# A change to a kernel

A Trainium2 kernel in raw Bass. Each change is traced through the code before it is run; then its result is given, and at the end why.

## The inputs

From the reference program:

~~~python
kernel_name = 'mk_seq_postln_d2_jaxref_r8_5e0c7b'
~~~

The reference program's inputs, by name, type and shape:

~~~text
L0_attn_x: float32 [4, 512, 256]
L0_attn_q_kernel: float32 [256, 256]
L0_attn_k_kernel: float32 [256, 64]
L0_attn_v_kernel: float32 [256, 64]
L0_attn_out_kernel: float32 [256, 256]
L0_ffn_w_gating: float32 [2, 256, 1024]
L0_ffn_w_linear: float32 [1024, 256]
L1_attn_Wq: float32 [256, 1024]
L1_attn_Wk: float32 [256, 1024]
L1_attn_Wv: float32 [256, 2048]
L1_attn_Wg: float32 [256, 2048]
L1_attn_Ws: float32 [256, 1024]
L1_attn_Wo: float32 [2048, 256]
L1_attn_g_norm_weight: float32 [128]
L1_ffn_SU_ug: float32 [256]
L1_ffn_SU_dp: float32 [1024]
L1_ffn_Wscale_ug: float32 [2048]
L1_ffn_Wscale_dp: float32 [256]
L1_ffn_W_up: float32 [1024, 256]
L1_ffn_W_gate: float32 [1024, 256]
L1_ffn_W_down: float32 [256, 1024]
~~~

## The kernel

This version passes the check below. Parts that the changes do not touch are left out, as marked.

~~~python
import numpy as np
import concourse.bass as bass
from concourse import mybir
from contextlib import ExitStack
BATCH, T, C = 4, 512, 256
TOK = 128
NCH = T // TOK
KT = C // 128
HEADS, KV, HD = 16, 4, 16
QK = C + KV * HD
QKV = C + 2 * KV * HD
FF = 1024
FT = FF // 128
H1, DK, DV = 16, 64, 128
PAIRS = H1 // 2
QKS, VG = 3 * 128, 4 * 128
LN_EPS, RMS_EPS, GNORM_EPS = 1e-5, 1e-6, 1e-5
CLAMP = 32.0
W_SCALE = 256.0
def build_program(nc, a, out):
    f32, f16, bf16, f8 = mybir.dt.float32, mybir.dt.float16, mybir.dt.bfloat16, mybir.dt.float8e4
    i32, u16 = mybir.dt.int32, mybir.dt.uint16
    MAGIC = 1.5 * 2.0 ** 20
    MAGIC_B16 = 1.5 * 2.0 ** 4
    ALU, ACT, AX = mybir.AluOpType, mybir.ActivationFunctionType, mybir.AxisListType
    ctx = ExitStack()
    with ctx:
        def sb(name, shape, dt=f32):
            return ctx.enter_context(nc.sbuf_tensor(name + "_sb", shape, dt))
        def sem(name):
            return ctx.enter_context(nc.semaphore(name))
# ... lines 32 to 39 left out
        w_out1 = sb("w_out1", [128, H1, C])
# ... lines 41 to 48 left out
        A_WORDS, B_WORDS = 16384, 25650
        region_a = sb("region_a", [128, A_WORDS])
        region_b = sb("region_b", [128, B_WORDS])
        at = [0]
        def view(words, pattern=None, **kw):
            v = region_b[:, at[0]:at[0] + words]
            at[0] += words
            assert at[0] <= B_WORDS
            return v.rearrange(pattern, **kw) if pattern else v
# ... lines 58 to 93 left out
        x_b16 = view(NCH * C // 2).bitcast(bf16).rearrange("p (c n) -> p c n", c=NCH)
        xt_b16 = view(KT * T // 2).bitcast(bf16).rearrange("p (k t) -> p k t", k=KT)
        gate_b16 = view(T).bitcast(bf16).rearrange("p (s t) -> p s t", s=2)
        gelu_g = view(T).bitcast(bf16).rearrange("p (s t) -> p s t", s=2)
        up_b16 = view(T).bitcast(bf16).rearrange("p (s t) -> p s t", s=2)
        hid = view(FT * T // 2).bitcast(bf16)
        hid_magic = view(T).bitcast(bf16)
        hid_sum = view(T).bitcast(bf16)
        hid_r = view(BATCH * FT * T // 2).bitcast(bf16)
        W_PART = KT * PAIRS * (QKS + VG) // BATCH
        w_hi, w_lo = (region_a[:, n * 2 * W_PART:(n + 1) * 2 * W_PART].bitcast(f16) for n in range(2))
        w1_raw = w_out1[:, :, :].rearrange("p h n -> p (h n)")[:, 0:W_PART]
        at[0] = 0
        ot = view(H1 * T, "p (h t) -> p h t", h=H1)
        spare = KT * PAIRS * (QKS + VG)
        xt_hi, xt_lo = (region_a[:, spare + n * T:spare + (n + 1) * T].bitcast(f16).rearrange("p (k t) -> p k t", k=KT)
                        for n in range(2))
        og = region_a[:, spare + KT * T:A_WORDS].rearrange("p (c h d) -> p c h d", c=NCH, h=2)
        qz, kt_, et, v1, gs = [], [], [], [], []
        for _ in range(2):
            qz.append(view(2 * T, "p (h t) -> p h t", h=2))
# ... lines 115 to 140 left out
        def view_a(words, k=None):
            v = region_a[:, at_a[0]:at_a[0] + words]
            at_a[0] += words
            return v.rearrange("p (k n) -> p k n", k=k) if k else v
# ... lines 145 to 153 left out
        ps = ctx.enter_context(nc.psum_tensor("ps", [128, 8, 512], f32))
        names = """consts_loaded w0_loaded ident_cast
            xt0_loaded qkv_done ssq_done var_done rstd_done v_copied qn_done ropeparts_done rope_done
            hi_done copies_done lo_done q4t_placed kz_placed q4t_copied kzt_copied pads_done kz_zeroed
            v_staged scores_done exp_done probs_free enc_copied enc_turned rden_done enc_done
            ff0_loaded w_magic_ready w_sum_ready w_raw_used enc_staged enc0_turned enc0_t_ready out0_done
            res_ready bn_ready moments_ready ln_var_ready ln_rstd_ready ln_ready
            x_magic_ready x_sum_ready x_b16_ready xb_turned xt_b16_ready gate0_done up0_done gate0_rounded up0_rounded gelu_ready hid_ready
            exp2_ready magic_ready hid_sum_ready hid_r_ready down0_done
            w1_loaded w1_scaled w1_hi_ready w1_split wo_loaded gnorm_folded xs_staged x_turned xt_ready xt_lo_ready
            q_done k_done s_done vg_done q_ready k_ready s_clipped e_ready vg_read gate_ready
            a_done a_masked k_turned e_turned ktok_ready etok_ready csum_ready cinv_ready
            dv_done dk_done statek_ready statev_ready ok_done okn_ready ok_turned top_ready shifted_ready
            pv_ready total_ready pv_turned pc_ready b_done b_masked o_done ssq1_ready total2_ready var1_ready
            gain_ready og_ready og_turned ot_ready wo_done
            w2_loaded wu_done wu_scaled wd_done wd_stage x4_staged x4_turned xt4_ready gate1_done up1_done silu_ready
            hid1_ready down1_done out_stored""".split()
        S = {n: sem(n) for n in names}
        (consts_loaded, w0_loaded, ident_cast, xt0_loaded, qkv_done, ssq_done, var_done, rstd_done, v_copied,
         qn_done, ropeparts_done, rope_done, hi_done, copies_done, lo_done, q4t_placed, kz_placed, q4t_copied,
         kzt_copied, pads_done, kz_zeroed, v_staged, scores_done, exp_done, probs_free, enc_copied,
         enc_turned, rden_done, enc_done, ff0_loaded, w_magic_ready, w_sum_ready, w_raw_used, enc_staged,
         enc0_turned, enc0_t_ready, out0_done, res_ready, bn_ready, moments_ready, ln_var_ready,
         ln_rstd_ready, ln_ready, x_magic_ready, x_sum_ready, x_b16_ready, xb_turned, xt_b16_ready,
         gate0_done, up0_done, gate0_rounded, up0_rounded, gelu_ready, hid_ready, exp2_ready, magic_ready,
         hid_sum_ready, hid_r_ready, down0_done, w1_loaded, w1_scaled, w1_hi_ready, w1_split, wo_loaded,
         gnorm_folded, xs_staged, x_turned, xt_ready, xt_lo_ready, q_done, k_done, s_done, vg_done, q_ready,
         k_ready, s_clipped, e_ready, vg_read, gate_ready, a_done, a_masked, k_turned, e_turned, ktok_ready,
         etok_ready, csum_ready, cinv_ready, dv_done, dk_done, statek_ready, statev_ready, ok_done, okn_ready,
         ok_turned, top_ready, shifted_ready, pv_ready, total_ready, pv_turned, pc_ready, b_done, b_masked,
         o_done, ssq1_ready, total2_ready, var1_ready, gain_ready, og_ready, og_turned, ot_ready, wo_done,
         w2_loaded, wu_done, wu_scaled, wd_done, wd_stage, x4_staged, x4_turned, xt4_ready, gate1_done,
         up1_done, silu_ready, hid1_ready, down1_done, out_stored) = [S[n] for n in names]
        UNITS = BATCH * KV
        PAIRSTEPS = 2 * NCH
        PRIMED = (qkv_done, enc0_turned, x_turned, s_done, lo_done, copies_done, kz_placed, hid_ready,
                  gate_ready, hid1_ready, rstd_done, hi_done, enc_turned, ln_ready, e_ready,
                  cinv_ready, pc_ready, total2_ready, var1_ready, kzt_copied, q4t_copied, enc_copied,
                  enc_done, xt_b16_ready, res_ready, up0_rounded, b_masked, ot_ready, og_ready)
        def primed(count):
            return count + 1
        TAIL, FRONT = 0, 1
        def ln_power(pool, n, s=TAIL):
            pool.wait_ge(ln_var_ready, n + 1)
            nc.gpsimd.tensor_tensor(ln_rstd[:, s], ln_var[:, s], half[:, 0:NCH], ALU.pow).then_inc(ln_rstd_ready, 1)
        def layer_norm_steps(dve, n, dst, s=TAIL):
            def statistics():
                dve.wait_ge(res_ready, primed(n + 1))
                for c in range(NCH):
                    last = nc.vector.bn_stats(bn[:, s, c, :], res[s][:, c, :])
                last.then_inc(bn_ready, 1)
            def variance():
                dve.wait_ge(bn_ready, n + 1)
                nc.vector.memset(wait_carrier[:, :], 0.0)
                for c in range(NCH):
                    last = nc.vector.bn_aggr(moments[:, s, c, :], bn[:, s, c, :])
                last.then_inc(moments_ready, 1)
                dve.wait_ge(moments_ready, n + 1)
                nc.vector.tensor_scalar(ln_var[:, s].unsqueeze(2), moments[:, s, :, 1:2], LN_EPS, None,
                                        ALU.add).then_inc(ln_var_ready, 1)
            def normalise():
                dve.wait_ge(ln_rstd_ready, n + 1)
                for c in range(NCH):
                    last = nc.vector.tensor_scalar(dst[:, c, :], res[s][:, c, :], moments[:, s, c, 0:1], ln_rstd[:, s, c:c + 1],
                                                   ALU.subtract, ALU.mult)
                last.then_inc(ln_ready, 1)
            return [statistics, variance, normalise]
        def layer_norm(dve, n, dst):
            for step in layer_norm_steps(dve, n, dst):
                step()
        def batch_of(tile, b):
            return tile[:, b] if isinstance(b, int) else tile[:, bass.ds(b, 1)].rearrange("p a c n -> p (a c) n")
        block = ctx.enter_context(nc.Block())
        @block.sync
        def _(sp):
# ... lines 229 to 237 left out
            for n in range(3):
                if n:
                    sp.wait_ge(w_raw_used, 2 * n)
                sp.dma_start(w_raw, a["w_ff0"][n]).then_inc(ff0_loaded, 16)
            def stage_enc(b):
                sp.wait_ge(enc0_turned, primed(b))
                for k in range(KV):
                    sp.dma_start(enc_now[:, :, k * 64:(k + 1) * 64],
                                 enc_all[:, bass.ds(b * KV + k, 1)].rearrange("p k c n -> p (k c) n")).then_inc(enc_staged, 16)
            sp.wait_ge(enc_done, primed(UNITS))
            for b in range(BATCH):
                stage_enc(b)
                if b:
                    sp.wait_ge(w1_split, b)
                sp.dma_start(w1_raw, a["w_all"][b]).then_inc(w1_loaded, 16)
            sp.wait_ge(w1_split, BATCH)
            sp.dma_start(w_out1[:, :, :], a["w_out1"]).then_inc(wo_loaded, 16)
            sp.dma_start(gnorm[:, :], a["gnorm"]).then_inc(wo_loaded, 16)
            sp.wait_ge(ln_ready, primed(2 * BATCH))
            with sp.Fori(0, BATCH) as b:
                sp.wait_ge(x_turned, primed(b))
                sp.dma_start(xs[:, :, :].rearrange("p c n -> p (c n)"),
                             x[:, bass.ds(b, 1)].rearrange("p a c n -> p (a c n)")).then_inc(xs_staged, 16)
            sp.wait_ge(vg_done, BATCH * PAIRS * NCH)
            for dst, src in ((wu_raw, a["w_ug"]), (wd_raw, a["w_down"]), (su_ug, a["su_ug"]), (su_dp, a["su_dp"]),
                             (ws_ug, a["ws_ug"]), (ws_dp, a["ws_dp"])):
                sp.dma_start(dst, src).then_inc(w2_loaded, 16)
            def stage_x4(b):
                sp.dma_start(xs[:, :, :].rearrange("p c n -> p (c n)"),
                             x[:, bass.ds(b, 1)].rearrange("p a c n -> p (a c n)")).then_inc(x4_staged, 16)
            def store(b):
                sp.wait_ge(ln_ready, primed(3 * BATCH + b + 1))
                sp.dma_start(out[:, bass.ds(b, 1)], x[:, bass.ds(b, 1)]).then_inc(out_stored, 16)
            sp.wait_ge(x_turned, primed(BATCH))
            sp.wait_ge(ln_ready, primed(2 * BATCH + 1))
            stage_x4(0)
            sp.wait_ge(ln_ready, primed(3 * BATCH))
            with sp.Fori(0, BATCH - 1) as b:
                sp.wait_ge(x4_turned, b + 1)
                stage_x4(b + 1)
                store(b)
            store(BATCH - 1)
            sp.wait_ge(out_stored, 16 * BATCH)
        @block.gpsimd
        def _(pool):
# ... lines 283 to 287 left out
            nc.gpsimd.memset(v_all[:, :, :, :, 17:32], 0.0)
            nc.gpsimd.memset(kz, 0.0).then_inc(pads_done, 1)
            pool.wait_ge(pads_done, 1)
            nc.gpsimd.memset(v_now, 0.0).then_inc(probs_free, 2)
            pool.wait_ge(probs_free, 2)
            with pool.Fori(0, BATCH) as b:
                pool.wait_ge(var_done, b + 1)
                nc.gpsimd.tensor_tensor(rstd0, var0, half[:, :].rearrange("p (k c) -> p k c", k=2),
                                        ALU.pow).then_inc(rstd_done, 1)
            v_flat = v_all.rearrange("p b k c d -> p (b k) c d")
            with pool.Fori(0, UNITS) as u:
                pool.wait_ge(v_copied, BATCH)
                pool.wait_ge(probs_free, u * NCH + 2)
                nc.gpsimd.tensor_tensor(v_now, v_flat[:, bass.ds(u, 1)].rearrange("p a c d -> p (a c) d"),
                                        zeros[:, :].rearrange("p (c d) -> p c d", c=NCH), ALU.add).then_inc(v_staged, 1)
            def round_x(b):
                pool.wait_ge(x_magic_ready, 2 * b + 2)
                nc.gpsimd.tensor_tensor(x_sum, batch_of(x, b).rearrange("p c n -> p (c n)"), x_magic, ALU.add).then_inc(x_sum_ready, 1)
                pool.wait_ge(x_sum_ready, b + 1)
                nc.gpsimd.tensor_tensor(x_b16.rearrange("p c n -> p (c n)"), x_sum, x_magic,
                                        ALU.subtract).then_inc(x_b16_ready, 1)
            def split_low(b):
                pool.wait_ge(w1_hi_ready, b + 1)
                hi, lo = ((w[:, b * W_PART:(b + 1) * W_PART] if isinstance(b, int) else w[:, bass.ds(b * W_PART, W_PART)])
                          for w in (w_hi, w_lo))
                nc.gpsimd.tensor_tensor(lo, w1_raw, hi, ALU.subtract).then_inc(w1_split, 1)
            ln_power(pool, 0, FRONT)
            round_x(0)
            ln_power(pool, 1, FRONT)
            round_x(1)
            split_low(0)
            with pool.Fori(1, BATCH - 1) as b:
                ln_power(pool, b * 2, FRONT)
                ln_power(pool, b * 2 + 1)
                round_x(b + 1)
# ... lines 323 to 325 left out
            ln_power(pool, 2 * BATCH - 1)
            pool.wait_ge(wo_loaded, 2 * 16)
            nc.gpsimd.tensor_scalar(w_out1[:, :, :], w_out1[:, :, :], gnorm[:, :], 0.5 / W_SCALE, ALU.mult,
                                    ALU.mult).then_inc(gnorm_folded, 1)
            pool.wait_ge(ln_ready, primed(2 * BATCH))
            nc.gpsimd.memset(qz[0], 0.0)
            nc.gpsimd.memset(qz[1], 0.0)
            nc.gpsimd.memset(pcz, 0.0).then_inc(pads_done, 1)
            with pool.Fori(0, BATCH) as b:
                def gain_power(it):
                    pool.wait_ge(var1_ready, primed(it + 1))
                    nc.gpsimd.tensor_tensor(gain, var1, half[:, :], ALU.pow).then_inc(gain_ready, 1)
                with pool.Fori(0, PAIRS) as p:
                    gain_power(b * PAIRS + p)
# ... lines 340 to 343 left out
        def _(act):
            act.wait_ge(pads_done, 1)
            def act_squares(b):
                for c in range(NCH):
                    act.wait_ge(qkv_done, primed(b * NCH + (c + 1)))
                    nc.scalar.activation(squares[:, c, 0:C], ps[:, c, 0:C], ACT.Square, accum_out=ssq0[:, 0, c:c + 1])
                    last = nc.scalar.activation(squares[:, c, C:QK], ps[:, c, C:QK], ACT.Square,
                                                accum_out=ssq0[:, 1, c:c + 1])
                    last.then_inc(ssq_done, 1)
                last = nc.scalar.copy(v_all[:, bass.ds(b, 1), :, :, 0:16].rearrange("p a k c d -> p c (a k) d"),
                                      ps[:, 0:4, QK:QKV].rearrange("p c (k d) -> p c k d", d=HD))
                last.then_inc(v_copied, 1)
            def act_high_parts(b):
                act.wait_ge(rope_done, b + 1)
                act.wait_ge(kz_placed, primed(b * NCH))
                qv = rope_a[:, :, 0:C].rearrange("p c (h d) -> p c h d", d=HD)
                kv = rope_a[:, :, C:QK].rearrange("p c (k d) -> p c k d", d=HD)
                nc.scalar.copy(q4[:, :, :, 0, :], qv)
                nc.scalar.copy(kz[:, :, :, 0, :], kv).then_inc(hi_done, 1)
                nc.scalar.copy(q4[:, :, :, 1, :], qv)
                for z in (2, 12, 14):
                    last = nc.scalar.copy(kz[:, :, :, z, :], kv)
                last.then_inc(copies_done, 1)
                for c in range(NCH):
                    act.wait_ge(q4t_placed, b * NCH + (c + 1))
                    q4t_b = q4t[:, bass.ds(b, 1)]
                    nc.scalar.copy(q4t_b[:, :, :, c * TOK:(c + 1) * TOK].rearrange("p a h t -> p (a h) t"),
                                   ps[:, 4 + c, :].bitcast(f16).rearrange("p (h t) -> p h t", h=8)).then_inc(q4t_copied, 1)
            act_squares(0)
            with act.Fori(0, BATCH - 1) as b:
                act_squares(b + 1)
                act_high_parts(b)
            act_high_parts(BATCH - 1)
            with act.Fori(0, UNITS) as u:
                for k in range(PAIRSTEPS):
                    act.wait_ge(scores_done, u * PAIRSTEPS + (k + 1))
                    act.wait_ge(probs_free, u * NCH + (k // 2 + 1))
                    nc.scalar.activation(probs[:, k % 4], ps[:, 2 * (k % 2):2 * (k % 2) + 2, :], ACT.Exp).then_inc(exp_done, 1)
            def act_enc_t(b):
                act.wait_ge(enc0_turned, primed(b + 1))
                nc.scalar.copy(enc_t, ps[:, 0:2, :]).then_inc(enc0_t_ready, 1)
            def act_xt_b16(b):
                act.wait_ge(xb_turned, b + 1)
                nc.scalar.copy(xt_b16.rearrange("p k t -> p (k t)"), ps[:, 0, :].bitcast(bf16)).then_inc(xt_b16_ready, 1)
            def act_ffn0(b, more=True):
                for m in range(FT):
                    act.wait_ge(gate0_done, b * FT + (m + 1))
                    act.wait_ge(hid_ready, primed(b * FT + max(m - 1, 0)))
                    nc.scalar.copy(gate_b16[:, m % 2], ps[:, 4 + 2 * (m % 2), :]).then_inc(gate0_rounded, 1)
                    act.wait_ge(up0_done, b * FT + (m + 1))
                    nc.scalar.copy(up_b16[:, m % 2], ps[:, 5 + 2 * (m % 2), :]).then_inc(up0_rounded, 1)
                    act.wait_ge(gate0_rounded, b * FT + (m + 1))
                    nc.scalar.activation(gelu_g[:, m % 2], gate_b16[:, m % 2], ACT.Gelu_apprx_tanh).then_inc(gelu_ready, 1)
                    if m == 1 and more:
                        act_enc_t(b + 1)
                    if m == 3:
                        act.wait_ge(w1_loaded, b * 16 + 16)
                        nc.scalar.activation(w1_raw, w1_raw, ACT.Copy, scale=W_SCALE).then_inc(w1_scaled, 1)
                    if m == 5:
                        act.wait_ge(w1_scaled, b + 1)
                        nc.scalar.copy(w_hi[:, b * W_PART:(b + 1) * W_PART] if isinstance(b, int)
                                       else w_hi[:, bass.ds(b * W_PART, W_PART)], w1_raw).then_inc(w1_hi_ready, 1)
                if more:
                    act_xt_b16(b + 1)
            act_enc_t(0)
            act_xt_b16(0)
            with act.Fori(0, BATCH - 1) as b:
                act_ffn0(b)
            act_ffn0(BATCH - 1, more=False)
            act.wait_ge(pads_done, 2)
            def act_turn_x(b):
                act.wait_ge(x_turned, primed(b + 1))
                nc.scalar.copy(xt_hi, ps[:, 0:2, :]).then_inc(xt_ready, 1)
            def act_project_steps(it, j):
                def queries():
                    act.wait_ge(q_done, it + 1)
                    nc.scalar.activation(qz[j][0:64, 0, :], ps[0:64, 0, :], ACT.Copy, scale=DK ** -0.5 / W_SCALE)
                    nc.scalar.activation(qz[j][64:128, 1, :], ps[64:128, 0, :], ACT.Copy,
                                         scale=DK ** -0.5 / W_SCALE).then_inc(q_ready, 1)
                def gates():
                    act.wait_ge(s_clipped, it + 1)
                    nc.scalar.activation(et[j], clipped, ACT.Exp, scale=1 / W_SCALE).then_inc(e_ready, 1)
                def values(c):
                    def f():
                        act.wait_ge(vg_done, it * NCH + (c + 1))
                        act.wait_ge(gate_ready, primed(it * NCH + max(c - 1, 0)))
                        nc.scalar.activation(v1[j][:, c, :], ps[:, c % 2, 0:256], ACT.Copy, scale=1 / W_SCALE)
                        nc.scalar.activation(tanh_g[:, c % 2], ps[:, c % 2, 256:512], ACT.Tanh,
                                             scale=0.5 / W_SCALE).then_inc(vg_read, 1)
                    return f
                return [queries, gates] + [values(c) for c in range(NCH)]
            def act_keep_o(it, p):
                act.wait_ge(og_turned, it + 1)
                for h in range(2):
                    last = nc.scalar.copy(ot[:, bass.ds(p * 2 + h, 1), :], ps[:, 1 + 4 * h:2 + 4 * h, :])
                last.then_inc(ot_ready, 1)
            def act_pair(it, p, nxt, before, turn_x=None):
                act.wait_ge(k_turned, it + 1)
                nc.scalar.copy(ktok.rearrange("p c n -> p (c n)"), ps[:, 4, 0:3 * 128]).then_inc(ktok_ready, 1)
                if turn_x:
                    turn_x()
# ... lines 445 to 479 left out
            def act_xt4(b):
                act.wait_ge(x4_turned, b + 1)
                nc.scalar.copy(xt4, ps[:, 0:2, :]).then_inc(xt4_ready, 1)
            def act_ffn1(b, more=True):
                for m in range(FT):
                    act.wait_ge(gate1_done, b * FT + (m + 1))
                    act.wait_ge(hid1_ready, primed(b * FT + max(m - 1, 0)))
                    nc.scalar.activation(silu_g[:, m % 2], ps[:, 4 + 2 * (m % 2), :], ACT.Silu,
                                         scale=ws_ug[:, FT + m:FT + m + 1]).then_inc(silu_ready, 1)
                if more:
                    act_xt4(b + 1)
# ... lines 491 to 495 left out
        def _(dve):
# ... lines 497 to 504 left out
            def variance0(b):
                dve.wait_ge(ssq_done, b * NCH + NCH)
                dve.wait_ge(rstd_done, primed(b))
                nc.vector.tensor_scalar(var0[:, 0], ssq0[:, 0], 16.0 / C, 16.0 * RMS_EPS, ALU.mult, ALU.add)
                nc.vector.tensor_scalar(var0[:, 1], ssq0[:, 1], 1.0 / 64, RMS_EPS, ALU.mult,
                                        ALU.add).then_inc(var_done, 1)
            def norm_and_rotate(b):
                dve.wait_ge(rstd_done, primed(b + 1))
                dve.wait_ge(v_copied, b + 1)
                nc.vector.tensor_tensor(qkn[:, :, 0:C], ps[:, 0:4, 0:C],
                                        rstd0[:, 0].unsqueeze(2).to_broadcast([128, NCH, C]), ALU.mult)
                nc.vector.tensor_tensor(qkn[:, :, C:QK], ps[:, 0:4, C:QK],
                                        rstd0[:, 1].unsqueeze(2).to_broadcast([128, NCH, 64]),
                                        ALU.mult).then_inc(qn_done, 1)
                dve.wait_ge(qn_done, b + 1)
                dve.wait_ge(lo_done, primed(b))
                dve.wait_ge(copies_done, primed(b))
                nc.vector.tensor_tensor(ra_h, qkn_h, cos_t.unsqueeze(2).to_broadcast([128, NCH, QK // HD, HD]), ALU.mult)
                nc.vector.tensor_tensor(rb_h[:, :, :, 0:hs], qkn_h[:, :, :, hs:HD],
                                        sin_t[:, :, 0:hs].unsqueeze(2).to_broadcast([128, NCH, QK // HD, hs]), ALU.mult)
                nc.vector.tensor_tensor(rb_h[:, :, :, hs:HD], qkn_h[:, :, :, 0:hs],
                                        sin_t[:, :, hs:HD].unsqueeze(2).to_broadcast([128, NCH, QK // HD, hs]),
                                        ALU.mult).then_inc(ropeparts_done, 1)
                dve.wait_ge(ropeparts_done, b + 1)
                nc.vector.tensor_tensor(rope_a, rope_a, rope_b, ALU.add).then_inc(rope_done, 1)
            def low_parts(b):
                dve.wait_ge(hi_done, primed(b + 1))
                qv = rope_a[:, :, 0:C].rearrange("p c (h d) -> p c h d", d=HD)
                kv = rope_a[:, :, C:QK].rearrange("p c (k d) -> p c k d", d=HD)
                for z in (2, 3):
                    nc.vector.tensor_tensor(q4[:, :, :, z, :], qv, q4[:, :, :, 0, :], ALU.subtract)
                for z in (1, 3, 13, 15):
                    last = nc.vector.tensor_tensor(kz[:, :, :, z, :], kv, kz[:, :, :, 0, :], ALU.subtract)
                last.then_inc(lo_done, 1)
            def keep_keys(b):
                for c in range(NCH):
                    dve.wait_ge(kz_placed, primed(b * NCH + (c + 1)))
                    kzt_b = kzt[:, bass.ds(b, 1)]
                    nc.vector.tensor_copy(kzt_b[:, :, :, :, c * TOK:(c + 1) * TOK].rearrange("p a k z t -> p (a k z) t"),
                                          ps[:, 4 + c, :].bitcast(f16).rearrange("p (h t) -> p h t", h=8)).then_inc(kzt_copied, 1)
            variance0(0)
            norm_and_rotate(0)
            variance0(1)
            low_parts(0)
            with dve.Fori(1, BATCH - 1) as b:
                norm_and_rotate(b)
                keep_keys(b - 1)
                variance0(b + 1)
                low_parts(b)
            norm_and_rotate(BATCH - 1)
            keep_keys(BATCH - 2)
            low_parts(BATCH - 1)
            keep_keys(BATCH - 1)
            def round_weights(n):
                dst = (w_ff0[:, 0, :], w_ff0[:, 1, :], w_lin0.rearrange("p k n -> p (k n)"))[n // 2]
                w = slice((n % 2) * 1024, (n % 2 + 1) * 1024)
                dve.wait_ge(ff0_loaded, 16 * (n // 2) + 16)
                if n:
# ... lines 563 to 569 left out
                dve.wait_ge(w_sum_ready, n + 1)
                nc.vector.tensor_tensor(dst[:, w], w_sum, w_magic, ALU.subtract).then_inc(w_raw_used, 1)
            def dve_unit(u):
                dve.wait_ge(probs_free, u * NCH + (NCH + 2))
# ... lines 574 to 592 left out
                def residual():
                    dve.wait_ge(out0_done, b + 1)
                    dve.wait_ge(ln_ready, primed(norms))
                    nc.vector.tensor_tensor(res[FRONT], x_b, ps[:, 0:2, :].rearrange("p s (c n) -> p (s c) n", c=2),
                                            ALU.add).then_inc(res_ready, 1)
                def power_of_two():
                    dve.wait_ge(ln_ready, primed(n + 1))
                    nc.vector.tensor_scalar(x_magic.bitcast(i32), x_flat.bitcast(i32), 0x7F800000, None,
                                            ALU.bitwise_and).then_inc(x_magic_ready, 1)
                def magic_number():
                    dve.wait_ge(x_magic_ready, magic + 1)
                    nc.vector.tensor_scalar(x_magic, x_magic, 2.0 ** -6, MAGIC, ALU.max, ALU.mult).then_inc(x_magic_ready, 1)
                return [residual] + layer_norm_steps(dve, n, x_b, FRONT) + [power_of_two, magic_number]
            def tail_steps(b, n, norms):
                def residual():
                    dve.wait_ge(down0_done, b + 1)
                    dve.wait_ge(ln_ready, primed(norms))
                    nc.vector.tensor_tensor(res[TAIL], batch_of(x, b), ps[:, 2:4, :].rearrange("p s (c n) -> p (s c) n", c=2),
                                            ALU.add).then_inc(res_ready, 1)
                return [residual] + layer_norm_steps(dve, n, batch_of(x, b))
# ... lines 613 to 650 left out
            def dve_turn_x(b):
                dve.wait_ge(xt_ready, b + 1)
                nc.vector.tensor_tensor(xt_lo, ps[:, 0:2, :], xt_hi, ALU.subtract).then_inc(xt_lo_ready, 1)
            def dve_project_steps(it, j):
                def keys():
                    dve.wait_ge(k_done, it + 1)
                    nc.vector.tensor_scalar(kt_[j], ps[:, 1, :], 1 / W_SCALE, None, ALU.mult).then_inc(k_ready, 1)
                def clip():
                    dve.wait_ge(s_done, primed(it + 1))
                    dve.wait_ge(e_ready, primed(it))
                    nc.vector.tensor_scalar(clipped, ps[:, 0, :], CLAMP * W_SCALE, -CLAMP * W_SCALE, ALU.min, ALU.max).then_inc(s_clipped, 1)
                def gate(c):
                    def f():
                        dve.wait_ge(vg_read, it * NCH + (c + 1))
                        nc.vector.scalar_tensor_tensor(gs[j][:, c, :], tanh_g[:, c % 2], 1.0, ps[:, c % 2, 256:512],
                                                       ALU.add, ALU.mult).then_inc(gate_ready, 1)
                    return f
                return [keys, clip] + [gate(c) for c in range(NCH)]
            mask_all = mask[:, :].unsqueeze(1).to_broadcast([128, 2 * NCH, TOK])
            def running_sum(it, j):
                dve.wait_ge(e_ready, primed(it + 1))
                dve.wait_ge(cinv_ready, primed(it))
                nc.vector.tensor_tensor_scan(csum, et[j], et[j], 0.0, ALU.add, ALU.bypass).then_inc(csum_ready, 1)
                dve.wait_ge(csum_ready, it + 1)
                dve.wait_ge(pc_ready, primed(it))
                nc.vector.reciprocal(cinv, csum).then_inc(cinv_ready, 1)
            def norm_and_gate(it, j):
                dve.wait_ge(gain_ready, it + 1)
                for c in range(NCH):
                    for h in range(2):
                        g = 2 * c + h
                        last = nc.vector.scalar_tensor_tensor(og[:, c, h, :], ps[:, 6 + c // 2, (g % 4) * DV:(g % 4 + 1) * DV],
                                                              gain[:, g:g + 1], gs[j][:, c, h * DV:(h + 1) * DV],
                                                              ALU.mult, ALU.mult)
                last.then_inc(og_ready, 1)
# ... lines 686 to 780 left out
                def butterfly(n, r, src, dst):
                    def f():
                        dve.wait_ge(wd_stage, n + 1)
                        sv, dv = (w.rearrange("p (a z r) n -> p a z (r n)", z=2, r=r) for w in (src, dst))
                        nc.vector.tensor_tensor(dv[:, :, 0], sv[:, :, 0], sv[:, :, 1], ALU.add)
                        nc.vector.tensor_tensor(dv[:, :, 1], sv[:, :, 0], sv[:, :, 1], ALU.subtract).then_inc(wd_stage, 1)
                    return f
                def scale_rows():
                    dve.wait_ge(wd_stage, 4)
                    nc.vector.scalar_tensor_tensor(wd_a, wd_b, FF ** -0.5, su_dp.unsqueeze(2).to_broadcast([128, FT, C]),
                                                   ALU.mult, ALU.mult).then_inc(wd_stage, 1)
                def scale_columns():
                    dve.wait_ge(wd_stage, 5)
                    nc.vector.tensor_tensor(w_dn, wd_a, ws_dp.unsqueeze(1).to_broadcast([128, FT, C]),
                                            ALU.mult).then_inc(wd_stage, 1)
                return [butterfly(0, 1, wd_a, wd_b), butterfly(1, 2, wd_b, wd_a), butterfly(2, 4, wd_a, wd_b),
                        scale_rows, scale_columns]
            def tail1_steps(b):
                def residual():
                    dve.wait_ge(down1_done, b + 1)
                    dve.wait_ge(ln_ready, primed(3 * BATCH + b))
                    nc.vector.tensor_tensor(res[TAIL], batch_of(x, b), ps[:, 2:4, :].rearrange("p s (c n) -> p (s c) n", c=2),
                                            ALU.add).then_inc(res_ready, 1)
                return [residual] + layer_norm_steps(dve, 3 * BATCH + b, batch_of(x, b))
            def dve_ffn1(b, between):
                for m in range(FT):
                    dve.wait_ge(silu_ready, b * FT + (m + 1))
                    dve.wait_ge(up1_done, b * FT + (m + 1))
                    nc.vector.scalar_tensor_tensor(hid1[:, m, :], ps[:, 5 + 2 * (m % 2), :], ws_ug[:, m:m + 1],
                                                   silu_g[:, m % 2], ALU.mult, ALU.mult).then_inc(hid1_ready, 1)
                    if m < len(between):
                        between[m]()
# ... lines 813 to 818 left out
        def _(pe):
            pe.wait_ge(ident_cast, 1)
            pe.wait_ge(w0_loaded, 4 * 16)
            def project_qkv(b):
                pe.wait_ge(xt0_loaded, b * 16 + 16)
                for c in range(NCH):
                    for k in range(KT):
                        last = nc.tensor.matmul(ps[:, c, 0:QKV], xt0[:, k, c * TOK:(c + 1) * TOK], w_qkv[:, k, :],
                                                start=(k == 0), stop=(k == KT - 1))
                    last.then_inc(qkv_done, 1)
# ... lines 829 to 856 left out
            def scores(u, k):
                sc, j = k // 2, k % 2
                for z in range(2):
                    last = nc.tensor.matmul(ps[:, 2 * (k % 2) + z, :], kzf[:, bass.ds(u * 1024 + (z * T + sc * TOK), TOK)],
                                            q4f[:, bass.ds(u * 1024 + j * T, T)], start=True, stop=True)
                last.then_inc(scores_done, 1)
            def turn_enc(u):
                pe.wait_ge(enc_copied, primed(u + 1))
                pe.wait_ge(enc_done, primed(u))
                for c in range(NCH):
                    last = nc.tensor.transpose(ps[:, 5, c * TOK:(c + 1) * TOK], enc_sb[:, c * TOK:(c + 1) * TOK], ident[:, :])
                last.then_inc(enc_turned, 1)
# ... lines 869 to 894 left out
            def turn_enc_now(b):
                pe.wait_ge(enc_staged, b * (16 * KV) + 16 * KV)
                for k in range(KT):
                    for c in range(NCH):
                        last = nc.tensor.transpose(ps[:, k, c * TOK:(c + 1) * TOK], enc_now[:, c, k * 128:(k + 1) * 128],
                                                   ident[:, :])
                last.then_inc(enc0_turned, 1)
            def project_out0(b):
                pe.wait_ge(enc0_t_ready, b + 1)
                for c in range(NCH):
                    for k in range(KT):
                        last = nc.tensor.matmul(ps[:, c // 2, (c % 2) * C:(c % 2 + 1) * C],
                                                enc_t[:, k, c * TOK:(c + 1) * TOK], w_out0[:, k, :],
                                                start=(k == 0), stop=(k == KT - 1))
                last.then_inc(out0_done, 1)
            def turn_x_b16(b):
                pe.wait_ge(x_b16_ready, b + 1)
                for k in range(KT):
                    for c in range(NCH):
                        last = nc.tensor.transpose(ps[:, 0, :].bitcast(bf16)[:, k * T + c * TOK:k * T + (c + 1) * TOK],
                                                   x_b16[:, c, k * 128:(k + 1) * 128], identb[:, :])
                last.then_inc(xb_turned, 1)
                pe.wait_ge(xt_b16_ready, primed(b + 1))
            def down0(b, norms=None):
                pe.wait_ge(hid_r_ready, (b + 1) * (FT // 2))
                if norms:
                    pe.wait_ge(res_ready, primed(norms))
                for c in range(NCH):
                    for k in range(FT):
                        at_k = k * T + c * TOK
                        w = (hid_r[:, b * FT * T + at_k:b * FT * T + at_k + TOK] if isinstance(b, int)
                             else hid_r[:, bass.ds(b * (FT * T) + at_k, TOK)])
                        last = nc.tensor.matmul(ps[:, 2 + c // 2, (c % 2) * C:(c % 2 + 1) * C], w, w_lin0[:, k, :],
                                                start=(k == 0), stop=(k == FT - 1))
                last.then_inc(down0_done, 1)
            def pe_ffn0(b, before=True, more=True):
                for m in range(FT):
                    pe.wait_ge(up0_rounded, primed(b * FT + max(m - 1, 0)))
                    for g, done in ((0, gate0_done), (1, up0_done)):
                        for k in range(KT):
                            last = nc.tensor.matmul(ps[:, 4 + 2 * (m % 2) + g, :],
                                                    w_ff0[:, k, g * FF + m * 128:g * FF + (m + 1) * 128], xt_b16[:, k, :],
                                                    start=(k == 0), stop=(k == KT - 1))
                        last.then_inc(done, 1)
                    if m == 1:
                        if more:
                            turn_enc_now(b + 1)
                        if before:
                            down0(b - 1)
                    if m == 2 and more:
                        project_out0(b + 1)
                if more:
                    turn_x_b16(b + 1)
            turn_enc_now(0)
            project_out0(0)
            turn_x_b16(0)
            pe_ffn0(0, before=False)
            with pe.Fori(1, BATCH - 1) as b:
                pe_ffn0(b)
            pe_ffn0(BATCH - 1, more=False)
            down0(BATCH - 1, 2 * BATCH - 1)
            pe.wait_ge(pads_done, 2)
            pe.wait_ge(w1_split, BATCH)
            def turn_x(b):
                pe.wait_ge(xs_staged, b * 16 + 16)
                pe.wait_ge(gate_ready, primed(b * (PAIRS * NCH)))
                for k in range(KT):
                    for c in range(NCH):
                        last = nc.tensor.transpose(ps[:, k, c * TOK:(c + 1) * TOK], xs[:, c, k * 128:(k + 1) * 128], ident[:, :])
                last.then_inc(x_turned, 1)
                pe.wait_ge(xt_ready, b + 1)
                pe.wait_ge(xt_lo_ready, b + 1)
            products = [(k, w, xp) for k in range(KT) for w, xp in ((w_hi, xt_hi), (w_lo, xt_hi), (w_hi, xt_lo))]
            def columns_of(w, k, p, first, n):
                return w[:, bass.ds(p * (QKS + VG) + (k * PAIRS * (QKS + VG) + first), n)]
            def pe_project_steps(it, p, j, turned=False):
                def project(bank, n, free, done):
                    def f():
                        free()
                        for i, (k, w, xp) in enumerate(products):
                            last = nc.tensor.matmul(ps[:, bank, :], columns_of(w, k, p, n * 128, 128), xp[:, k, :],
                                                    start=(i == 0), stop=(i == len(products) - 1))
                        last.then_inc(done, 1)
                    return f
                def values(c):
                    def f():
                        if c == 0:
                            pe.wait_ge(s_clipped, it + 1)
                        elif c == 1:
                            pe.wait_ge(k_ready, it + 1)
                            if turned:
                                pe.wait_ge(ot_ready, primed(it - 1))
                        else:
                            pe.wait_ge(gate_ready, primed(it * NCH + (c - 1)))
                        for i, (k, w, xp) in enumerate(products):
                            last = nc.tensor.matmul(ps[:, c % 2, :], xp[:, k, c * TOK:(c + 1) * TOK],
                                                    columns_of(w, k, p, QKS, VG), start=(i == 0), stop=(i == len(products) - 1))
                        last.then_inc(vg_done, 1)
                    return f
                return [project(0, 0, lambda: pe.wait_ge(gate_ready, primed(it * NCH)), q_done),
                        project(1, 1, lambda: None, k_done),
                        project(0, 2, lambda: pe.wait_ge(q_ready, it + 1), s_done)] + [values(c) for c in range(NCH)]
            def turn_o(it):
                pe.wait_ge(og_ready, primed(it + 1))
                for h in range(2):
                    for c in range(NCH):
                        last = nc.tensor.transpose(ps[:, 1 + 4 * h, c * TOK:(c + 1) * TOK], og[:, c, h, :], ident[:, :])
                last.then_inc(og_turned, 1)
# ... lines 1003 to 1085 left out
                def place(c, h):
                    return ps[:, 6 + c // 2, ((c % 2) * 2 + h) * DV:((c % 2) * 2 + h + 1) * DV]
# ... lines 1088 to 1098 left out
                def heads(first, end):
                    for h in range(first, end):
                        for c in range(NCH):
                            last = nc.tensor.matmul(ps[:, 2 + c // 2, (c % 2) * C:(c % 2 + 1) * C],
                                                    ot[:, h, c * TOK:(c + 1) * TOK], w_out1[:, h, :],
                                                    start=(h == 0 and c % 2 == 0), stop=(h == H1 - 1 and c % 2 == 1))
                    return last
# ... lines 1106 to 1147 left out
            def turn_x4(b):
                pe.wait_ge(x4_staged, b * 16 + 16)
                for k in range(KT):
                    for c in range(NCH):
                        last = nc.tensor.transpose(ps[:, k, c * TOK:(c + 1) * TOK], xs[:, c, k * 128:(k + 1) * 128], ident[:, :])
                last.then_inc(x4_turned, 1)
            def pe_ffn1(b, more=True):
# ... lines 1155 to 1167 left out
                for k in range(FT):
# ... lines 1169 to 1172 left out
                    for c in range(NCH):
                        last = nc.tensor.matmul(ps[:, 2 + c // 2, (c % 2) * C:(c % 2 + 1) * C],
                                                hid1[:, k, c * TOK:(c + 1) * TOK], w_dn[:, k, :],
                                                start=(k == 0 and c % 2 == 0), stop=(k == FT - 1 and c % 2 == 1))
                last.then_inc(down1_done, 1)
            pe.wait_ge(wu_scaled, 2)
            turn_x4(0)
            pe.wait_ge(wd_stage, 1)
            with pe.Fori(0, BATCH - 1) as b:
                pe_ffn1(b)
            pe_ffn1(BATCH - 1, more=False)
def kernel(**inputs):
# ... lines 1185 to 1188 left out
    def rows(m):
        return np.ascontiguousarray(m.reshape(-1, 128, m.shape[-1]).transpose(1, 0, 2))
    def columns(v):
        return np.ascontiguousarray(v.reshape(-1, 128).T)
# ... lines 1193 to 1203 left out
        "su_dp": columns(w["L1_ffn_SU_dp"]),
        "ws_ug": columns(w["L1_ffn_Wscale_ug"]),
        "ws_dp": np.broadcast_to(w["L1_ffn_Wscale_dp"], (128, C)),
    }
    gating = w["L0_ffn_w_gating"].transpose(1, 0, 2).reshape(KT, 128, 2 * FF)
    a["w_ff0"] = np.stack([gating[0], gating[1], rows(w["L0_ffn_w_linear"]).reshape(128, FT * C)])
    heads = [("L1_attn_Wq", 2 * DK), ("L1_attn_Wk", 2 * DK), ("L1_attn_Ws", 2 * DK), ("L1_attn_Wv", 2 * DV),
             ("L1_attn_Wg", 2 * DV)]
    w_all = np.concatenate([w[n].reshape(KT, 128, PAIRS, d) for n, d in heads], 3).transpose(1, 0, 2, 3)
    a["w_all"] = w_all.reshape(128, BATCH, -1).transpose(1, 0, 2)
    a["ident"] = np.eye(128, dtype=f32)
    a["mask"] = np.triu(np.ones((128, 128), f32))
    h = np.ones((1, 1), f32)
    while len(h) < 128:
        h = np.block([[h, h], [h, -h]])
    a["had"] = np.stack([h, -h], 1)
    inv_freq = f32(1) / f32(10000) ** (np.arange(0, HD, 2, dtype=f32) / f32(HD))
    angle = np.arange(T, dtype=f32)[:, None] * inv_freq[None, :]
    for n, t in (("cos", [np.cos(angle), np.cos(angle)]), ("sin", [-np.sin(angle), np.sin(angle)])):
# ... lines 1223 to 1225 left out
    for n, v in a.items():
        v = np.ascontiguousarray(v)
        arrays[f"in_{n}"] = v
        views[n] = nc.dram_tensor(f"in_{n}", v.shape, mybir.dt.from_np(v.dtype), kind="ExternalInput").ap()
    out = nc.dram_tensor("out_x", (128, BATCH, NCH, C), mybir.dt.float32, kind="ExternalOutput").ap()
# ... lines 1231 to 1234 left out
~~~

## The check

Each version is built for the chip and then run in the instruction-level simulator with its race detector on. The run must end, and the outputs must be finite and agree with the reference within bounds. A version can fail by a data race, a semaphore race, a deadlock, NaN or inf, wrong values, a read of memory that it has not written, or a refusal by the build. The simulator fills memory that was never written with NaN and refuses most reads of bytes that still belong to an earlier tile.

## Change 1, to the kernel above

~~~diff
--- before.py
+++ after.py
@@ -100,9 +100,11 @@
         hid_magic = view(T).bitcast(bf16)
         hid_sum = view(T).bitcast(bf16)
         hid_r = view(BATCH * FT * T // 2).bitcast(bf16)
-        W_PART = KT * PAIRS * (QKS + VG) // BATCH
-        w_hi, w_lo = (region_a[:, n * 2 * W_PART:(n + 1) * 2 * W_PART].bitcast(f16) for n in range(2))
-        w1_raw = w_out1[:, :, :].rearrange("p h n -> p (h n)")[:, 0:W_PART]
+        W_ALL = KT * PAIRS * (QKS + VG)
+        PARTS = 2 * BATCH
+        W_PART = W_ALL // PARTS
+        w_hi, w_lo = (region_a[:, n * (W_ALL // 2):(n + 1) * (W_ALL // 2)].bitcast(f16) for n in range(2))
+        w1_raw = [w_out1[:, :, :].rearrange("p h n -> p (h n)")[:, n * W_PART:(n + 1) * W_PART] for n in range(2)]
         at[0] = 0
         ot = view(H1 * T, "p (h t) -> p h t", h=H1)
         spare = KT * PAIRS * (QKS + VG)
@@ -246,11 +248,17 @@
                                  enc_all[:, bass.ds(b * KV + k, 1)].rearrange("p k c n -> p (k c) n")).then_inc(enc_staged, 16)
             sp.wait_ge(enc_done, primed(UNITS))
             for b in range(BATCH):
-                stage_enc(b)
-                if b:
-                    sp.wait_ge(w1_split, b)
-                sp.dma_start(w1_raw, a["w_all"][b]).then_inc(w1_loaded, 16)
-            sp.wait_ge(w1_split, BATCH)
+                if b == 0:
+                    stage_enc(0)
+                for n in (2 * b, 2 * b + 1):
+                    if b:
+                        sp.wait_ge(w1_split, n - 1)
+                    sp.dma_start(w1_raw[n % 2], a["w_all"][n]).then_inc(w1_loaded, 16)
+                if b == 0:
+                    stage_enc(1)
+                if b < BATCH - 2:
+                    stage_enc(b + 2)
+            sp.wait_ge(w1_split, PARTS)
             sp.dma_start(w_out1[:, :, :], a["w_out1"]).then_inc(wo_loaded, 16)
             sp.dma_start(gnorm[:, :], a["gnorm"]).then_inc(wo_loaded, 16)
             sp.wait_ge(ln_ready, primed(2 * BATCH))
@@ -307,10 +315,10 @@
                 nc.gpsimd.tensor_tensor(x_b16.rearrange("p c n -> p (c n)"), x_sum, x_magic,
                                         ALU.subtract).then_inc(x_b16_ready, 1)
             def split_low(b):
-                pool.wait_ge(w1_hi_ready, b + 1)
-                hi, lo = ((w[:, b * W_PART:(b + 1) * W_PART] if isinstance(b, int) else w[:, bass.ds(b * W_PART, W_PART)])
-                          for w in (w_hi, w_lo))
-                nc.gpsimd.tensor_tensor(lo, w1_raw, hi, ALU.subtract).then_inc(w1_split, 1)
+                for n in range(2):
+                    pool.wait_ge(w1_hi_ready, b * 2 + (n + 1))
+                    hi, lo = (w[:, bass.ds(b * (2 * W_PART) + n * W_PART, W_PART)] for w in (w_hi, w_lo))
+                    nc.gpsimd.tensor_tensor(lo, w1_raw[n], hi, ALU.subtract).then_inc(w1_split, 1)
             ln_power(pool, 0, FRONT)
             round_x(0)
             ln_power(pool, 1, FRONT)
@@ -364,6 +372,7 @@
                 for z in (2, 12, 14):
                     last = nc.scalar.copy(kz[:, :, :, z, :], kv)
                 last.then_inc(copies_done, 1)
+            def act_keep_queries(b):
                 for c in range(NCH):
                     act.wait_ge(q4t_placed, b * NCH + (c + 1))
                     q4t_b = q4t[:, bass.ds(b, 1)]
@@ -371,9 +380,11 @@
                                    ps[:, 4 + c, :].bitcast(f16).rearrange("p (h t) -> p h t", h=8)).then_inc(q4t_copied, 1)
             act_squares(0)
             with act.Fori(0, BATCH - 1) as b:
+                act_high_parts(b)
                 act_squares(b + 1)
-                act_high_parts(b)
+                act_keep_queries(b)
             act_high_parts(BATCH - 1)
+            act_keep_queries(BATCH - 1)
             with act.Fori(0, UNITS) as u:
                 for k in range(PAIRSTEPS):
                     act.wait_ge(scores_done, u * PAIRSTEPS + (k + 1))
@@ -396,13 +407,13 @@
                     nc.scalar.activation(gelu_g[:, m % 2], gate_b16[:, m % 2], ACT.Gelu_apprx_tanh).then_inc(gelu_ready, 1)
                     if m == 1 and more:
                         act_enc_t(b + 1)
-                    if m == 3:
-                        act.wait_ge(w1_loaded, b * 16 + 16)
-                        nc.scalar.activation(w1_raw, w1_raw, ACT.Copy, scale=W_SCALE).then_inc(w1_scaled, 1)
-                    if m == 5:
-                        act.wait_ge(w1_scaled, b + 1)
-                        nc.scalar.copy(w_hi[:, b * W_PART:(b + 1) * W_PART] if isinstance(b, int)
-                                       else w_hi[:, bass.ds(b * W_PART, W_PART)], w1_raw).then_inc(w1_hi_ready, 1)
+                    if m in (2, 5):
+                        act.wait_ge(w1_loaded, b * 32 + 16 * (m // 2))
+                        nc.scalar.activation(w1_raw[m // 5], w1_raw[m // 5], ACT.Copy, scale=W_SCALE).then_inc(w1_scaled, 1)
+                    if m in (3, 6):
+                        act.wait_ge(w1_scaled, b * 2 + m // 3)
+                        nc.scalar.copy(w_hi[:, bass.ds(b * (2 * W_PART) + (m // 6) * W_PART, W_PART)],
+                                       w1_raw[m // 6]).then_inc(w1_hi_ready, 1)
                 if more:
                     act_xt_b16(b + 1)
             act_enc_t(0)
@@ -544,13 +555,13 @@
                                           ps[:, 4 + c, :].bitcast(f16).rearrange("p (h t) -> p h t", h=8)).then_inc(kzt_copied, 1)
             variance0(0)
             norm_and_rotate(0)
+            low_parts(0)
             variance0(1)
-            low_parts(0)
             with dve.Fori(1, BATCH - 1) as b:
                 norm_and_rotate(b)
                 keep_keys(b - 1)
+                low_parts(b)
                 variance0(b + 1)
-                low_parts(b)
             norm_and_rotate(BATCH - 1)
             keep_keys(BATCH - 2)
             low_parts(BATCH - 1)
@@ -954,7 +965,7 @@
             pe_ffn0(BATCH - 1, more=False)
             down0(BATCH - 1, 2 * BATCH - 1)
             pe.wait_ge(pads_done, 2)
-            pe.wait_ge(w1_split, BATCH)
+            pe.wait_ge(w1_split, PARTS)
             def turn_x(b):
                 pe.wait_ge(xs_staged, b * 16 + 16)
                 pe.wait_ge(gate_ready, primed(b * (PAIRS * NCH)))
@@ -1210,7 +1221,7 @@
     heads = [("L1_attn_Wq", 2 * DK), ("L1_attn_Wk", 2 * DK), ("L1_attn_Ws", 2 * DK), ("L1_attn_Wv", 2 * DV),
              ("L1_attn_Wg", 2 * DV)]
     w_all = np.concatenate([w[n].reshape(KT, 128, PAIRS, d) for n, d in heads], 3).transpose(1, 0, 2, 3)
-    a["w_all"] = w_all.reshape(128, BATCH, -1).transpose(1, 0, 2)
+    a["w_all"] = w_all.reshape(128, 2 * BATCH, -1).transpose(1, 0, 2)
     a["ident"] = np.eye(128, dtype=f32)
     a["mask"] = np.triu(np.ones((128, 128), f32))
     h = np.ones((1, 1), f32)
~~~

### Trace

1. The hunks in order.
   - Views: `W_ALL`=2·8·896=14336, `PARTS`=8, `W_PART` goes from 3584 to 1792. `w_hi`/`w_lo` cover region_a words 0:7168 and 7168:14336. `w1_raw` becomes two views of `w_out1`.
   - Sync: eight `w_all` loads on `w1_loaded`, two per batch. `stage_enc` calls move. The final wait is for `PARTS`.
   - Pool `split_low`: two halves, `w1_hi_ready` and `w1_split`.
   - ACT front: `act_high_parts` is split, `act_keep_queries` is new, and the loop is reordered.
   - ACT `act_ffn0`: scaling at m=2 and 5, high copies at m=3 and 6.
   - DVE: `low_parts` moves before `variance0`.
   - PE: the wait becomes `w1_split` ≥ 8.
   - Host: `w_all` is reshaped to 8 parts.

2. Do the sizes and slices agree? Before, `w_hi` was region_a 0:2·3584=0:7168; now it is 0:`W_ALL // 2`=0:7168. Each is 14336 f16 columns. `w1_raw` is 0:1792 and 1792:3584 of `w_out1`, which has 16·256=4096 words. The host array becomes (8, 128, 1792). Part 2b+n goes to column b·3584+n·1792: part 0 at 0, part 3 at 5376, part 7 at 12544, ending at 14336. This is the same concatenated order as before, so the later `columns_of` indices still find their data.

3. Are the new operands legal? `bass.ds(b * (2 * W_PART) + n * W_PART, W_PART)` is used with a plain integer b as well as with a loop variable. `act_squares(0)` already uses `bass.ds(b, 1)` with an integer. The f16 start is element aligned, and Pool touches SBUF only: `w1_raw[n]`, `hi`, `lo`. Legal.

4. The ACT front reorder: could it deadlock? Batch 0: DVE runs `norm_and_rotate(0)` and gives `rope_done`=1. It then runs `low_parts(0)`, which waits `hi_done` ≥ primed(1)=2. ACT runs `act_squares(0)`, then `act_high_parts(0)` on `rope_done` ≥ 1, and raises `hi_done` to 2. DVE then finishes `low_parts(0)` and waits in `variance0(1)` for `ssq_done` ≥ 8. That comes from `act_squares(1)`, which waits only on `qkv_done`. `act_keep_queries(0)` follows, so query copies still come after the next batch's squares, as before. The PE turning code is left out (turn_qk), so its exact place is not visible, but neither printed order makes squares depend on the query copies.

5. Middle trip b=1: `act_high_parts(1)` waits `rope_done` ≥ 2 from `norm_and_rotate(1)`. That needs `lo_done` ≥ 2 and `copies_done` ≥ 2, both of batch 0 and already given. DVE `keep_keys(0)` comes before `low_parts(1)`, and `act_high_parts(1)` follows `act_keep_queries(0)`, which lets batch 0 placing finish. The last trip calls `act_high_parts(3)` and then `act_keep_queries(3)`, with DVE in `norm_and_rotate(3)`, `keep_keys(2)`, `low_parts(3)`, `keep_keys(3)`. No cycle among the printed waits.

6. Is `ssq0` overwritten too early? `act_squares(2)` writes it after `act_high_parts(1)` saw `rope_done` ≥ 2. That follows `rstd_done` for batch 1, which follows the `var_done` of `variance0(1)`, the reader. Similarly `rope_a` is rewritten only after `lo_done` and `copies_done`. Safe.

7. The sync order: could `stage_enc` and the weight loads hang? b=0: `stage_enc(0)` waits `enc0_turned` ≥ 1; loads 0 and 1 go out; `stage_enc(1)` waits ≥ 2, from `turn_enc_now(0)`; `stage_enc(2)` waits ≥ 3, from `turn_enc_now(1)` in `pe_ffn0(0)`. b=1: load 2 on `w1_split` ≥ 1, load 3 on ≥ 2, then `stage_enc(3)` on ≥ 4. Loads 4 to 7 wait for 3 to 6. `split_low(0)` runs on Pool after `round_x(1)` and needs the highs of `act_ffn0(0)`; `turn_enc_now(2)` was already staged. No circular wait appears.

8. Reuse of the raw buffers: load n waits `w1_split` ≥ n−1, which is the split of part n−2 on the same half. Pool's split comes after ACT's high copy by `w1_hi_ready` ≥ 2b+n+1, so the earlier readers are done. `w1_scaled` waits: m=3 wants 2b+1, m=6 wants 2b+2; the scalings at m=2 and 5 are ACT's own, in that order. The final `w1_split` ≥ 8 orders the `w_out1` load.

9. Now the load counts. ACT at b=0, m=2 waits `w1_loaded` ≥ 16·(2//2)=16; at m=5 it waits ≥ 32. The sync lines are
   `if b: sp.wait_ge(w1_split, n - 1)` and `sp.dma_start(w1_raw[n % 2], a["w_all"][n]).then_inc(w1_loaded, 16)`.
   For b=0 there is no wait between loads 0 and 1, so both are in flight on one semaphore. Can 16 be reached without load 0 being complete? The Trainium skill's page on DMA says that a semaphore counts the engines of a DMA one by one. With two DMAs in flight on one semaphore, a wait for the first's total can be met by the second's early engines. Completion is not FIFO per issuing engine either. So `w1_loaded` ≥ 16 can be met by load 1's increments while part of `w1_raw[0]` has not landed.

10. Does some other chain order it? Before m=2, ACT at m=1 ran `act_enc_t(1)`, which waits `enc0_turned` ≥ 3, through PE's `enc_staged` ≥ 128. The staging DMAs of `stage_enc(1)` were issued after loads 0 and 1 on the same queue. Their completion says nothing of loads 0 and 1, because the queue gives issue order only. Nothing else waits on load 0.

11. Middle trip: load 2 is issued at `w1_split` ≥ 1, which follows ACT's m=3 copy of part 0. ACT's m=5 wait for 32 can then be met by loads 0 and 2 while load 1 is outstanding. At b=1, m=2 the wait is 48, and load 3 may be in flight beside load 2. The earlier version issued load b only after `w1_split` ≥ b, so just one was ever in flight; that guard is what this change removed. The printed multi-DMA waits elsewhere ask for the whole group: `enc_staged` for 64 per batch, `wo_loaded` for 32.

12. Other places: PE's `PARTS` wait matches eight `w1_split` increments (two each from four `split_low` calls). The call for the last batches lies in left-out lines.

13. Ranking: the only fault found is `w1_loaded`, whose waits for 16, 32 and 48 can be met by increments of different unordered DMAs. It exists on every schedule as a relation, starting with loads 0 and 1. The scaling in place of `w1_raw[0]` beside a load still landing is its consequence in data, but the semaphore is the cause and should be reported first. The remaining doubt is whether the detector treats DMAs of one queue as completing in order. The forecast is a semaphore race.

Verdict before the run: it fails with a semaphore race (chance of passing: 17 in 100).

### Result

The version failed with a semaphore race.

~~~text
SemaphoreRace: Activation (I-609) waits for semaphore $159 w1_loaded >= 48, which can be met by SP (I-101) (incremented it to 48) and also by SP (I-103) (incremented it to 64): on hardware the wait may pass after either.
~~~

## Trying a fix

Step 11 found this fault: Activation's `w1_loaded` wait for 48 is the b=1, m=2 wait. I-101 is load 2, reaching 48; I-103 is load 3, reaching 64. Each half of `w1_raw` needs its own count, which also cures the waits for 16 and 32.

~~~diff
--- before.py
+++ after.py
@@ -163,5 +163,5 @@
             x_magic_ready x_sum_ready x_b16_ready xb_turned xt_b16_ready gate0_done up0_done gate0_rounded up0_rounded gelu_ready hid_ready
             exp2_ready magic_ready hid_sum_ready hid_r_ready down0_done
-            w1_loaded w1_scaled w1_hi_ready w1_split wo_loaded gnorm_folded xs_staged x_turned xt_ready xt_lo_ready
+            w1_loaded w1_odd_loaded w1_scaled w1_hi_ready w1_split wo_loaded gnorm_folded xs_staged x_turned xt_ready xt_lo_ready
             q_done k_done s_done vg_done q_ready k_ready s_clipped e_ready vg_read gate_ready
             a_done a_masked k_turned e_turned ktok_ready etok_ready csum_ready cinv_ready
@@ -179,5 +179,5 @@
          ln_rstd_ready, ln_ready, x_magic_ready, x_sum_ready, x_b16_ready, xb_turned, xt_b16_ready,
          gate0_done, up0_done, gate0_rounded, up0_rounded, gelu_ready, hid_ready, exp2_ready, magic_ready,
-         hid_sum_ready, hid_r_ready, down0_done, w1_loaded, w1_scaled, w1_hi_ready, w1_split, wo_loaded,
+         hid_sum_ready, hid_r_ready, down0_done, w1_loaded, w1_odd_loaded, w1_scaled, w1_hi_ready, w1_split, wo_loaded,
          gnorm_folded, xs_staged, x_turned, xt_ready, xt_lo_ready, q_done, k_done, s_done, vg_done, q_ready,
          k_ready, s_clipped, e_ready, vg_read, gate_ready, a_done, a_masked, k_turned, e_turned, ktok_ready,
@@ -254,5 +254,5 @@
                     if b:
                         sp.wait_ge(w1_split, n - 1)
-                    sp.dma_start(w1_raw[n % 2], a["w_all"][n]).then_inc(w1_loaded, 16)
+                    sp.dma_start(w1_raw[n % 2], a["w_all"][n]).then_inc((w1_loaded, w1_odd_loaded)[n % 2], 16)
                 if b == 0:
                     stage_enc(1)
@@ -409,5 +409,5 @@
                         act_enc_t(b + 1)
                     if m in (2, 5):
-                        act.wait_ge(w1_loaded, b * 32 + 16 * (m // 2))
+                        act.wait_ge((w1_loaded, w1_odd_loaded)[m // 5], b * 16 + 16)
                         nc.scalar.activation(w1_raw[m // 5], w1_raw[m // 5], ACT.Copy, scale=W_SCALE).then_inc(w1_scaled, 1)
                     if m in (3, 6):
~~~

Each semaphore then counts one half's four loads. Load n is issued after `w1_split` reaches n−1, hence after ACT's wait for load n−2 on the same semaphore, so no increment can stand in for another. One more semaphore is used: from $159 and the printed order the last becomes $225, below 256. The remaining risk is a fault this one hid in the reordered front loops or the left-out `split_low` calls; the trace found none. Chance of passing: 87 in 100.

The patched version passed the check.

The pass bears out one count per half of `w1_raw` and shows that no fault hidden behind `w1_loaded` stops the check; the patched version was not run on a chip. The patch cures the fault. It gives up one semaphore and keeps the two loads per batch and their overlap. The reordered ACT and DVE front loops passed along with it but were never run alone, so they are not proven on their own.

## Why change 1 failed

The rule comes from the Trainium skill's DMA page: a semaphore counts the engines of a DMA one by one, so two DMAs in flight on one semaphore let a count pass before the earlier has fully landed. Before the change, load b was issued only after `w1_split` ≥ b, which kept one load in flight.

A chip could be harmed: ACT could scale `w1_raw[0]` while load 2 is still landing.

The trace in hindsight. The trace's forecast was right. Step 9 gives the rule that decided it, and step 11 names the reported wait: "at b=1, m=2 the wait is 48, and load 3 may be in flight beside load 2".

Step 4 is false in "neither printed order makes squares depend on the query copies". In both orders `act_squares(2)` is queued on ACT behind the query copies of batch 0, one trip earlier. This raises no printed cycle.

Step 13 has the fault "starting with loads 0 and 1"; the message names only the wait for 48 and does not say why 16 is not named. By the DMA page an increment lands only after its engine's earlier writes, with no order across engines. A 128-partition copy uses all 16 engines, so if the staging DMAs are such copies, their full completion does cover loads 0 and 1. Step 10 is then false in "says nothing of loads 0 and 1", and its chain covers the wait for 16 in step 9 and the wait for 32 in step 11. It does not cover 48, because `stage_enc(2)`, the last staging that ACT needs before that wait, is issued before load 2. On the same condition the fix had nothing to cure in the waits for 16 and 32, though it says that it "also cures" them.

Steps 4 and 12 touch left-out lines and say so.

To carry over. When a change splits one DMA load into two buffers that may be in flight together, check each wait on their shared semaphore. An increment that the wait does not count is safe if it is ordered after the wait or after the increments that the wait counts, and a wait for the full count of all the loads issued so far is safe too if every later load is so ordered. Where none of these holds, one semaphore for each slot, as the Trainium skill's DMA page advises, removes the race.
